# A change to a kernel

A Trainium2 kernel in raw Bass. Each change is traced through the code before it is run; then its result is given, and at the end why.

## The inputs

From the reference program:

~~~python
kernel_name = 'mk_xattn_ffn_d1_seqx_r2_4e2d91'
~~~

The reference program's inputs, by name, type and shape:

~~~text
x: float32 [8, 512, 2048]
ctx_4096: float32 [8, 512, 2048]
L0_xattn_Wt: float32 [512, 512]
L0_xattn_Wp: float32 [512, 512]
L0_xattn_Wg: float32 [512, 512]
L0_xattn_Wz: float32 [512, 64]
L0_xattn_gn_w: float32 [512]
L0_xattn_gn_b: float32 [512]
L0_ffn_up: float32 [16, 128, 512]
L0_ffn_down: float32 [16, 512, 128]
L0_ffn_perm: int32 [2048]
~~~

## The kernel

This version passes the check below. Parts that the changes do not touch are left out, as marked.

~~~python
from collections import Counter, defaultdict
from contextlib import ExitStack
import concourse.bass as bass
from concourse import mybir
F32 = mybir.dt.float32
F32R = mybir.dt.float32r
I32 = mybir.dt.int32
U32 = mybir.dt.uint32
ALU = mybir.AluOpType
ACT = mybir.ActivationFunctionType
AXIS = mybir.AxisListType
B = 8
C = 512
D = 2048
P = 128
NT = C // P
W = 512
NQ = D // W
ND = D // P
NM = 4
EPS = 1e-5
NRAW = 3
NFB = 6
TURN = [(15.9, 19.0, 22.3, 25.5)] + [(10.2, 15.0, 19.6, 24.2)] * 6
SBT = 5
UPS = (0, 2, 3)
S_EARLY = ([(-1 + 0.2 * dt, 0.5 + 0.2 * dt) for dt in range(4)],
           [(2.0, 2.5), (2.25, 2.75), (3.0, 3.25), (3.5, 3.75)])
S_LOAD = (-13, -10, -7, -2.8, -1, 3.2, 4.8, 6.8)
S_LATE = {4: 2.55, 5: 2.8, 6: 3.3, 7: 4.4}
def units(i):
    if i == 0:
        return []
    if i == 1:
        return [(h, [0]) for h in range(8, 16)]
    if i == 2:
        return [(h, [1]) for h in range(8, 16)] + [(h, [0, 1]) for h in range(4)]
    if i == 3:
        return [(h, [0, 1]) for h in range(4, 8)] + [(h, [2]) for h in range(8)]
    half = [8 * ((i + 1) % 2) + h for h in range(8)]
    ws = [(h, [i - 2, i - 1]) for h in half]
    if i == B - 1:
        rest = [8 + h for h in range(8)]
        ws += [(h, [i - 1]) for h in rest[:4]] + [(h, [i - 1, i]) for h in rest[4:]]
        ws += [(h, [i]) for h in range(ND) if h not in rest[4:]]
    return ws
class Counts:
    def __init__(self):
        self.n = Counter()
        self.at = {}
    def up(self, signal, *key, sem=None, by=1):
        sem = sem or signal
        assert (signal, *key) not in self.at, (signal, key)
        self.n[sem] += by
        self.at[(signal, *key)] = (sem, self.n[sem])
        return (sem, self.n[sem])
    def dma(self, signal, *key, sem=None, count=1):
        return self.up(signal, *key, sem=sem, by=16 * count)
def plan():
    n = Counts()
    at, order, free, slot = n.at, [], {}, {}
# ... lines 62 to 64 left out
    def put(t, stage, *a):
        tasks.append((t, len(tasks), stage, a))
    def take(*buffers):
        return [t for k in buffers for t in held.pop(k, [])]
    def give(token, *buffers):
        for k in buffers:
            held[k].append(token)
    def ring(what, size):
        k = nxt[what] % size
        nxt[what] += 1
        return k
    def banks(k):
        return ("PP", k, 0), ("PP", k, 1)
    def parts(i):
        return (1, 2) if i == 0 or i % 2 else (2, 1)
    def s_half(i, dt):
        k = (dt + 2 * (i == 1)) % 4
        return ("R", 0 if k < 2 else parts(i)[0], k % 2)
    def y_unit(i, q):
        u, v = parts(i)
        return u if q % 2 else v
    def load_s(i, j):
        k = slot["s", i, j] = ring("raw", NRAW)
        free["s", i, j] = take(("raw", k))
        n.dma("s", i, j, sem=f"raw{k}", count=2)
        order.append(("load_s", i, j))
    def s_hi(i, dt):
        free["shi", i, dt] = take(s_half(i, dt))
        slot["half", i, dt] = s_half(i, dt)[1:]
        give(n.up("shi", i, dt), ("raw", slot["s", i, dt // 2]))
        order.append(("s_hi", i, dt))
    def s_lo(i, dt):
        give(n.up("slo", i, dt), ("raw", slot["s", i, dt // 2]))
        order.append(("s_lo", i, dt))
    def s_mm(i, dt, c1):
        if dt == 0:
            free["sb", i, c1] = take(("PP", c1 // 2, c1 % 2))
        t = n.up("smm", i, dt, c1)
        if c1 == NT - 1:
            give(t, s_half(i, dt))
        order.append(("s_mm", i, dt, c1))
    def load_x(i, ct):
        free["x", i, ct] = take(("X", ct))
        n.dma("x", i, ct, sem=f"xin{ct}")
        order.append(("load_x", i, ct))
    def bn_x(i, ct, q):
        n.up("bn1", i, ct, q)
        order.append(("bn_x", i, ct, q))
    def aggr_x(i):
        for ct in range(NT):
            n.up("mv1", i, ct)
        free["nmu", i] = take(("nmu",))
        n.up("nmu", i)
        order.append(("aggr_x", i))
    def root_x(i):
        free["rs1", i] = take(("rs1",))
        n.up("ve1", i)
        n.up("rs1", i)
        order.append(("root_x", i))
    def load_c(i, q):
        k = slot["c", i, q] = ring("raw", NRAW)
        free["c", i, q] = take(("raw", k))
        n.dma("c", i, q, sem=f"raw{k}")
        order.append(("load_c", i, q))
    def y_hi(i, q):
        u = slot["y", i, q] = y_unit(i, q)
        free["yhi", i, q] = take(("R", u, 0), ("R", u, 1))
        give(n.up("yhi", i, q), ("raw", slot["c", i, q]))
        order.append(("y_hi", i, q))
    def y_lo(i, q):
        give(n.up("ylo", i, q), ("raw", slot["c", i, q]))
        order.append(("y_lo", i, q))
    def add_c(i, q, ct):
        give(n.up("xc", i, q, ct), ("raw", slot["c", i, q]))
        order.append(("add_c", i, q, ct))
    def sum_c(i):
        free["scol", i] = take(("scol",))
        n.up("sst", i, 0)
        n.up("sst", i, 1)
        order.append(("sum_c", i))
    def store_sum(i):
        give(n.dma("vs", i), ("scol",))
        order.append(("store_sum", i))
    def spread_sum(i):
        free["sb", i] = take(("FB", SBT))
        n.dma("sb", i, sem="sbt")
        order.append(("spread_sum", i))
    def s_fix(i, c1):
        t = n.up("sfix", i, c1)
        if c1 == NT - 1:
            give(t, ("FB", SBT), ("nmu",))
        order.append(("s_fix", i, c1))
    def s_evh(i, c1):
        if c1 == 0:
            free["sev", i] = take(("R", 0, 0), ("R", 0, 1))
        t = n.up("sevh", i, c1)
        give(t, ("PP", c1 // 2, c1 % 2))
        order.append(("s_evh", i, c1))
    def s_evl(i, c1):
        t = n.up("sevl", i, c1)
        give(t, ("PP", c1 // 2, c1 % 2))
        if c1 == NT - 1:
            give(t, ("rs1",))
        order.append(("s_evl", i, c1))
    def y_mm(i, q, ot):
        free["y", i, q, ot] = take(("PP", 2 + ot // 2, ot % 2))
        t = n.up("ymm", i, q, ot)
        if ot == NT - 1:
            give(t, ("R", slot["y", i, q], 0), ("R", slot["y", i, q], 1))
        order.append(("y_mm", i, q, ot))
    def y_ev(i, q, pr):
        free["z", i, q, pr] = take(("Z", q, 2 * pr), ("Z", q, 2 * pr + 1))
        give(n.up("yev", i, q, pr), *banks(2 + pr))
        order.append(("y_ev", i, q, pr))
    def bn_y(i, q, ot):
        n.up("bny", i, q, ot)
        order.append(("bn_y", i, q, ot))
    def aggr_y(i):
        free["mvy", i] = take(("mvy",))
        for ot in range(NT + 1):
            n.up("mvy", i, ot)
        order.append(("aggr_y", i))
    def load_wph(i):
        free["wphl", i] = take(("HX",))
        n.dma("wphl", i)
        order.append(("load_wph", i))
    def load_wpl(i):
        u = parts(i)[1]
        free["wpll", i] = take(("R", u, 0), ("R", u, 1))
        n.dma("wpll", i)
        order.append(("load_wpl", i))
    def load_wg(i):
        k = slot["wg", i] = slot["c", i, 3] if i in (2, 3) else ring("raw", NRAW)
        free["wg", i] = take(("raw", k))
        n.dma("wg", i, sem=f"raw{k}")
        order.append(("load_wg", i))
    def v_mm(i, ot):
        free["v", i, ot] = take(("PP", ot // 2, ot % 2))
        t = n.up("vmm", i, ot)
        if ot == NT - 1:
            u = parts(i)[1]
            give(t, ("HX",), ("R", 0, 0), ("R", 0, 1))
            give(t, *([("R", u, 0), ("R", u, 1)] if i else [("G", 0), ("G", 1)]))
        order.append(("v_mm", i, ot))
    def v_att(i, ot):
        if ot == 0:
            free["att", i] = take(("att",))
        t = n.up("att", i, ot)
        give(t, ("PP", ot // 2, ot % 2))
        if ot == NT - 1:
            give(t, ("raw", slot["wg", i]))
        order.append(("v_att", i, ot))
    def g_bank(i):
        return (3, 1) if i == 0 else (1, 1)
    def g_mean_mm(i):
        free["gm", i] = take(("PP", *g_bank(i)))
        give(n.up("gmm", i, 0), ("att",))
        order.append(("g_mean_mm", i))
    def g_mean(i):
        for what in ("gm", "diff", "square", "sum", "att"):
            t = n.up("gst", i, what)
        order.append(("g_mean", i))
    def g_var_mm(i):
        n.up("gmm", i, 1)
        order.append(("g_var_mm", i))
    def g_var_a(i):
        give(n.up("gst", i, "va"), ("PP", *g_bank(i)))
        n.up("gst", i, "vaa")
        order.append(("g_var_a", i))
    def g_root(i):
        n.up("gpw", i, 0)
        n.up("gpw", i, 1)
        order.append(("g_root", i))
    def g_var_b(i):
        free["A", i] = take(("A",))
        free["bc", i] = take(("bc",))
        for what in ("r", "A", "mA", "bc"):
            n.up("gst", i, what)
        order.append(("g_var_b", i))
    def mean_x1(i):
        free["nm1", i] = take(("nm1",))
        t = [n.up("nm1", i, k) for k in range(2)]
        give(t[0], ("mvy",))
        give(t[1], ("scol",))
        order.append(("mean_x1", i))
    def x1_piece(i, ct, hf):
        t = n.up("x1", i, ct, hf)
        give(t, ("X", ct))
        if (ct, hf) == (NT - 1, 1):
            give(t, ("A",))
        order.append(("x1_piece", i, ct, hf))
    def square_x1(i, ct, hf):
        k = 2 * ct + hf
        if k == 0:
            free["sq", i] = take(("sq",))
        if i < B - 1:
            free["sqj", i, k] = take(*banks(2 + k % 2))
        t = n.up("sq", i, ct, hf)
        if i < B - 1:
            give(t, *banks(2 + k % 2))
        order.append(("square_x1", i, ct, hf))
    def sum_sq(i):
        free["vr", i] = take(("vr",))
        give(n.up("vr", i), ("sq",))
        order.append(("sum_sq", i))
    def root_x1(i):
        free["sd", i] = take(("sd",))
        for k in range(3):
            t = n.up("rs2", i, k)
            if k == 0:
                give(t, ("vr",))
        order.append(("root_x1", i))
    def shift_x1(i):
        free["nm2", i] = take(("nm2",))
        n.up("nm2", i)
        t = n.up("mb", i)
        give(t, ("bc",), ("nm1",))
        order.append(("shift_x1", i))
    def store_sd(i):
        give(n.dma("vq", i, count=8), ("sd",))
        order.append(("store_sd", i))
    def spread_sd(i):
        free["sm", i] = take(("SM", i % 2))
        n.dma("sdmb", i, sem=f"sdmb{i % 2}")
        order.append(("spread_sd", i))
    def xln2(i, ct):
        t = n.up("xln2", i, ct)
        if ct == NT - 1:
            give(t, ("nm2",))
        order.append(("xln2", i, ct))
    def turn(i, q, ct):
        if ct == 0:
            if i < B - 1:
                fb, sm = [("FB", k) for k in range(4)], [("SM", k) for k in range(2)]
                slot["tb", i, q] = sm if i == 0 and q % 2 else fb
            else:
                slot["tb", i, q] = [("raw", ring("raw", NRAW))]
            free["tb", i, q] = take(*slot["tb", i, q])
        t = n.up("tr", i, q, ct)
        give(t, ("Z", q, ct))
        order.append(("turn", i, q, ct))
    def store_x(i, q):
        give(n.dma("xg", i, q, sem=f"xg{q}", count=4), *slot["tb", i, q])
        order.append(("store_x", i, q))
    def raw_w(h):
        if h > 7:
            return [("FB", 2 * (h % 2)), ("FB", 2 * (h % 2) + 1)]
        return [("raw", slot["c", 2 + h // 4, 2 - h // 2 % 2])]
    def load_raw(h):
        sem = f"rw{h % 2}" if h > 7 else f"rh{h}"
        free["rw", h] = take(*raw_w(h))
        n.dma("rw", h, sem=sem, count=2)
        slot["rw", h] = raw_w(h)[0], sem
        order.append(("load_raw", h))
    def w_hi(h):
        k = h % 2
        free["wsp", h] = take(("WW", k, 0), ("WW", k, 1))
        give(n.up("whi", h), *raw_w(h))
        order.append(("w_hi", h))
    def w_lo(h):
        give(n.up("wlo", h), *raw_w(h))
        order.append(("w_lo", h))
    def keep_w(h):
        give(n.dma("wk", h, sem=f"wk{h % 2}"), ("WW", h % 2, 0), ("WW", h % 2, 1))
        order.append(("keep_w", h))
    def load_w(w, h, j):
        k = w % 2
        free["w", w, j] = take(("WW", k, j))
        n.dma("w", w, j, sem=f"w{k}{j}")
        order.append(("load_w", w, h, j))
    def gather(f, b, h):
        k = f % NFB
        free["g", f] = take(("FB", k))
        n.dma("g", f, sem=f"fb{k}")
        order.append(("gather", f, b, h))
    def g_hi(f, b):
        free["ghi", f] = take(("G", f % 2))
        n.up("ghi", f)
        order.append(("g_hi", f, b))
    def g_lo(f, b):
        n.up("glo", f)
        order.append(("g_lo", f, b))
    def resid(f, b):
        n.up("rmul", f)
        give(n.up("radd", f), ("SM", b % 2))
        order.append(("resid", f, b))
    def up_mm(f, p, k, w):
        slot["up", f, p] = k
        free["up", f, p] = take(*banks(k))
        t = n.up("up", f, p)
        give(t, ("WW", w % 2, 0))
        if p:
            give(t, ("G", f % 2))
        order.append(("up_mm", f, p, w))
    def gelu(f, p, kk, i):
        s = kk % 3
        buf = ("HX",) if s == 2 else ("R", parts(i)[0], s)
        slot["h", f, p] = buf
        free["h", f, p] = take(buf)
        n.up("hhi", f, p)
        n.up("gelu", f, p)
        order.append(("gelu", f, p))
    def h_lo(f, p):
        give(n.up("hlo", f, p), *banks(slot["up", f, p]))
        order.append(("h_lo", f, p))
    def dn_mm(f, p, w):
        if p == 0:
            free["dn", f] = take(("PP", 1, f % 2))
        t = n.up("dn", f, p)
        give(t, slot["h", f, p], ("WW", w % 2, 1))
        order.append(("dn_mm", f, p, w))
    def add_r(f):
        give(n.up("rr", f), ("PP", 1, f % 2))
        order.append(("add_r", f))
    def scatter(f, b, h):
        k = f % NFB
        give(n.dma("sc", f, sem=f"sc{k}"), ("FB", k))
        order.append(("scatter", f, b, h))
    def constants():
        n.up("half", 0)
        n.up("half", 1)
        for k in range(3):
            n.up("avg", k)
        n.up("bd0")
        order.append(("constants",))
    def load_setup():
        n.dma("wt")
        for g in range(2 * NT):
            n.dma("wz", g)
        for what in ("perm", "gw", "gb"):
            n.dma(what)
        order.append(("load_setup",))
    def load_wp():
        k = slot["wp"] = ring("raw", NRAW)
        free["wp"] = take(("raw", k))
        n.dma("wp", sem=f"raw{k}")
        order.append(("load_wp",))
    def wp_hi():
        give(n.up("wph"), ("raw", slot["wp"]))
        order.append(("wp_hi",))
    def wp_lo():
        give(n.up("wpl"), ("raw", slot["wp"]))
        order.append(("wp_lo",))
    def keep_wp():
        give(n.dma("wpk", count=2), ("HX",), ("G", 0), ("G", 1))
        order.append(("keep_wp",))
    def fold_mm():
        for pr in range(2):
            t = n.up("wc", pr)
        for q in range(NQ):
            for ct in range(NT):
                give(t, ("Z", q, ct))
        order.append(("fold_mm",))
    def fold_hi(pr):
        n.up("wch", pr)
        order.append(("fold_hi", pr))
    def fold_lo(pr):
        give(n.up("wcl", pr), *banks(2 + pr))
        order.append(("fold_lo", pr))
    put(-20, constants)
    put(-1.5, load_setup)
    put(5.2, load_wp)
    put(8.0, wp_hi)
    put(8.1, wp_lo)
    put(9.5, keep_wp)
    put(4.5, fold_mm)
    for pr in range(2):
        put(5.5 + 0.1 * pr, fold_hi, pr)
        put(5.7 + 0.1 * pr, fold_lo, pr)
    for k, h in enumerate((10, 11, 12, 13, 14, 15, 8, 9)):
        t = 11 + 2.6 * k
        put(t, load_raw, h)
        put(t + 4, w_hi, h)
        put(t + 4.1, w_lo, h)
        put(t + 4.2, keep_w, h)
    base = [0, 36, 88] + [88 + 68 * k for k in range(1, B - 2)]
    f = 0
    w = 0
    w_used = {}
    kept = []
    for i in range(B):
        s0 = base[i]
        y0, v0, f0 = s0 + 16, s0 + 32, s0 + 36
        first = i == 0
        for k, h in enumerate(((), (), (2, 3, 0, 1), (6, 7, 4, 5))[i] if i < 4 else ()):
            put(y0 + (2.5, 5.2)[k // 2], load_raw, h)
            put(y0 + 5.6 + 1.8 * k, w_hi, h)
            put(y0 + 5.7 + 1.8 * k, w_lo, h)
            put(y0 + 5.8 + 1.8 * k, keep_w, h)
        for j in range(8):
            put(s0 + (S_LOAD[j] if i > 1 else 0.3 if (i, j) == (1, 2) else 2 * j - (5 if i or j else 10)), load_s, i, j)
        for dt in range(ND):
            t = s0 + (dt - 2.6 if i < 2 else dt - 4.4 if dt < 4 else S_LATE.get(dt, dt - 2.6))
            put(t, s_hi, i, dt)
            put(t + 0.2, s_lo, i, dt)
            for c1 in range(NT):
                put(s0 + (dt + 0.25 * c1 if i < 2 or dt > 3 else S_EARLY[c1 // 2][dt][c1 % 2]), s_mm, i, dt, c1)
        for q in range(NQ):
            for ct in range(NT):
                t = s0 + 2.2 + 3.3 * ct + 0.8 * q if i == 2 else s0 + (4 * q + ct) * 0.85 + 0.9
                t = 11.9 + 1.2 * q + 0.29 * ct if first else s0 + 9.3 + 1.6 * ct + 0.4 * q if i == 1 else t
                put(t, bn_x, i, ct, q)
        if first:
            for ct in range(NT):
                put(3 + 2 * ct, load_x, i, ct)
        put(y0 + 2, aggr_x, i)
        put(y0 + 2.1, root_x, i)
        late = 1.0 if i == 1 else 0
        for q, t in enumerate((s0 + 9, s0 + 11, s0 + 13, y0 + 1.5 + late)):
            put(t, load_c, i, q)
        put(y0 + (9 if i in (2, 3) else 2.5 + late), load_wg, i)
        for q, t in enumerate((y0 - 3, y0 + 0.4, y0 + 4.3, y0 + 8.3)):
            put(t, y_hi, i, q)
            put(t + 0.2, y_lo, i, q)
        for q, t in enumerate((y0 - 1, y0 + 1.2, y0 + 2.6, y0 + 4.6)):
            for ct in range(NT):
                put(t + 0.25 * ct + late, add_c, i, q, ct)
        put(y0 + 5.8 + late, sum_c, i)
        put(y0 + 5.9 + late, store_sum, i)
        put(y0 + 7.6 + late, spread_sum, i)
        for c1 in range(NT):
            put(y0 + 11.3 + 0.6 * c1, s_fix, i, c1)
            put(y0 + 11.5 + 0.6 * c1, s_evh, i, c1)
            put(y0 + 12.2 + 0.6 * c1, s_evl, i, c1)
# ... lines 489 to 496 left out
        if i:
            put(y0 + 1, load_wph, i)
            put(y0 + 12.1, load_wpl, i)
        for ot in range(NT):
            put(v0 + ot + (0.5 if i and ot == NT - 1 else 0), v_mm, i, ot)
            put(v0 + ot + (1.4 if i and ot == NT - 1 else 0.95), v_att, i, ot)
        put(v0 + 3.4, aggr_y, i)
        put(f0 + 1.2, g_mean_mm, i)
        put(f0 + 1.25, g_mean, i)
        put(f0 + 2.3, g_var_mm, i)
        put(f0 + 2.35, g_var_a, i)
        put(f0 + 2.4, g_root, i)
        put(f0 + (3.9 if first else 4.97), g_var_b, i)
        last = i == B - 1
        for k in range(8):
            ct, hf = k // 2, k % 2
            t = f0 + 5 + 0.8 * k if first else f0 + 7.95 + (1 if i == 1 else 1.33 if last else 2) * k
            put(t, x1_piece, i, ct, hf)
            put(t + 0.9 if first or last else base[i + 1] + 0.9 + 0.55 * k, square_x1, i, ct, hf)
            if hf and not last:
                put(base[2] - 1.5 + 3.3 * ct if i == 1 else t + 0.1, load_x, i + 1, ct)
        put(f0 + (4.1 if first else 5.1), mean_x1, i)
        e = f0 + 12 if first else f0 + 18.8 if last else base[i + 1] + 5.4
        put(e, sum_sq, i)
        put(e + 0.1, root_x1, i)
        put(e + 0.9, shift_x1, i)
        put(e + 1.2, store_sd, i)
        put(f0 + 30 if last else f0 + 29.5 if i == 0 else base[3] + 48.0 if i == 2 else e + 5, spread_sd, i)
        for ct in range(NT):
            put(e + 1.1 + (0.6 if first else 0.9) * ct, xln2, i, ct)
        for q in range(NQ):
            t = base[i + 1] + TURN[i][q] if not last else e + 4.9 + 1.5 * q
            for ct in range(NT):
                put(t + 0.25 * ct, turn, i, q, ct)
            put(t + 1, store_x, i, q)
        ws = units(i)
        gs = [(b, h, x) for x, (h, bs) in enumerate(ws) for b in bs]
        end = len(gs)
        for g, (b, h, x) in enumerate(gs):
            lead = f0 + 2 * g
            put(max(lead - 6, v0 - 3 if g == 0 else v0 - 1), gather, f, b, h)
            put(lead - (2.3 if g else 3.0), g_hi, f, b)
            put(lead - (2.1 if g else 2.8), g_lo, f, b)
            put(lead - 1.5, resid, f, b)
            for p in range(2):
# ... lines 542 to 545 left out
                if left < 3:
                    td = f0 + 2 * end + (-0.5 * left if last else (1.5, 0)[left - 1])
                put(tu, up_mm, f, p, UPS[(kk - 2 * end) % 3], w + x)
                put(tu + 0.6, gelu, f, p, kk, i)
                put(tu + 1.2, h_lo, f, p)
                put(td, dn_mm, f, p, w + x)
                w_used[w + x] = (tu + 0.55, td + 0.55)
            put(td + 0.45, add_r, f)
            put(td + 0.6, scatter, f, b, h)
            f += 1
        for x, (h, bs) in enumerate(ws):
            for j in range(2):
                if x < 2 and i in (1, 3):
                    kept.append((w + x, j, h))
                    continue
                t = w_used[w + x - 2][j]
                t = max(t, v0 if i == 2 else y0 + 7 + 2 * x) if x < 2 else t
                put(t, load_w, w + x, h, j)
        w += len(ws)
    for t, _, stage, a in sorted(tasks, key=lambda t: t[:2]):
        stage(*a)
    for x, j, h in kept:
        at["w", x, j] = at["wlo", h]
    return order, at, free, slot, n.n
class Passed:
    def __init__(self, engine, sems):
        self.engine, self.sems, self.seen = engine, sems, {}
    def wait_ge(self, sem, value):
        if self.seen.get(sem, 0) < value:
            self.seen[sem] = value
            self.engine.wait_ge(self.sems[sem], value)
def build(nc, *args):
    with ExitStack() as ctx:
        build_in(nc, ctx, *args)
def build_in(nc, ctx, x, cx, xT, cT, Wt, WpT, Wg, WzT, gnw, gnb, up, down, perm, outs):
    def sb(name, shape, dt=F32):
        return ctx.enter_context(nc.sbuf_tensor(name, shape, dt))
    def f32(ap):
        return ap.bitcast(F32)
    order, at, free, slot, total = plan()
    S = {name: ctx.enter_context(nc.semaphore("s_" + name)) for name in total}
    PP = [ctx.enter_context(nc.psum_tensor(f"PP{k}", [P, 2, 512], F32)) for k in range(4)]
    X = sb("X", [P, NT, D])
    Z = sb("Z", [P, NT, D])
    R = [sb(f"R{k}", [P, 8, 512], F32R) for k in range(3)]
    HX = sb("HX", [P, 4, 512], F32R)
    RAW = [sb(f"RAW{k}", [P, 4, 512]) for k in range(NRAW)]
    WC = sb("WC", [P, 2, NT, C], F32R)
    WW = [sb(f"WW{k}", [P, 4, 512], F32R) for k in range(2)]
    GG = sb("GG", [P, 4, 512], F32R)
    G = [GG[:, 2 * k:2 * k + 2, :] for k in range(2)]
    FB = sb("FB", [P, NFB, 512])
    SMM = sb("SMM", [P, 4, 512])
    SM = [SMM[:, 2 * k:2 * k + 2, :] for k in range(2)]
# ... lines 600 to 603 left out
    half = sb("half", [P, 2, NT])
# ... lines 605 to 622 left out
    xg_d = [nc.dram_tensor(f"xg_scratch{b}", [D, C], F32, kind="Internal") for b in range(B)]
    w_d = nc.dram_tensor("w_scratch", [ND, P, 4, 512], F32, kind="Internal")
    wp_d = nc.dram_tensor("wp_scratch", [P, 8, 512], F32, kind="Internal")
    vs_d = nc.dram_tensor("vs_scratch", [B, C], F32, kind="Internal")
    vq_d = nc.dram_tensor("vq_scratch", [B, 2, C], F32, kind="Internal")
    def cols(k):
        return slice(k * W, (k + 1) * W)
    def part(k):
        return slice(k * P, (k + 1) * P)
    def raw_tile(h):
        name, k = slot["rw", h][0]
        return FB[:, k:k + 2, :] if name == "FB" else RAW[k][:, 2 * (h % 2):2 * (h % 2) + 2, :]
    def s_bank(c1):
        return PP[c1 // 2][:, c1 % 2, :]
    def s_tile(i, dt, lo):
        u, h = slot["half", i, dt]
        return R[u][:, 4 * h + 2 * lo:4 * h + 2 * lo + 2, :]
    def s_raw(i, dt):
        return RAW[slot["s", i, dt // 2]][:].rearrange("p (w t) c -> p w t c", w=2)[:, :, dt % 2, :]
    def h_tile(f, p, lo):
        name, *k = slot["h", f, p]
        if name == "HX":
            return HX[:, 2 * lo:2 * lo + 2, :]
        return R[k[0]][:, 4 * k[1] + 2 * lo:4 * k[1] + 2 * lo + 2, :]
    def wpl_unit(i):
        return R[2 if i % 2 else 1] if i else GG
    def g_bank(i):
        return PP[3][:, 1, :] if i == 0 else PP[1][:, 1, :]
    def tb_tile(i, q):
        name, k = slot["tb", i, q][0]
        t = FB[:, 0:4, :] if name == "FB" else SMM[:] if name == "SM" else RAW[k][:]
        return t.rearrange("p a n -> p (a n)").rearrange("p (b c r) -> p b c r", b=16, c=4)
    def perm_of(h):
        return bass.IndirectOffsetOnAxis(ap=perm_sb[:, h:h + 1].bitcast(U32), axis=0)
    def tensor(eng):
        pe = Passed(eng, S)
        for stage, *a in order:
            if stage == "fold_mm":
                pe.wait_ge(*at["wt",])
                pe.wait_ge(*at["wz", 7])
                for ct in range(NT):
                    for ot in range(NT):
                        t = eng.matmul(PP[2 + ct // 2][:, ct % 2, part(ot)], Z[:, ot, part(ct)],
                                       Z[:, 0, 1024 + ot * P:1024 + (ot + 1) * P], start=True, stop=True)
                    if ct % 2:
# ... lines 668 to 749 left out
    def scalar(eng):
        act = Passed(eng, S)
        for stage, *a in order:
            if stage == "fold_hi":
                pr = a[0]
                act.wait_ge(*at["wc", pr])
                eng.copy(WC[:, 0, 2 * pr:2 * pr + 2, :], PP[2 + pr][:]).then_inc(S["wch"], 1)
            elif stage == "wp_hi":
                act.wait_ge(*at["wp",])
                eng.copy(HX[:], RAW[slot["wp"]][:]).then_inc(S["wph"], 1)
            elif stage == "s_hi":
                i, dt = a
                act.wait_ge(*at["s", i, dt // 2])
                for t in free["shi", i, dt]:
                    act.wait_ge(*t)
                eng.copy(s_tile(i, dt, 0), s_raw(i, dt)).then_inc(S["shi"], 1)
            elif stage == "y_hi":
                i, q = a
                act.wait_ge(*at["c", i, q])
                for t in free["yhi", i, q]:
                    act.wait_ge(*t)
                eng.copy(R[slot["y", i, q]][:, 0:4, :], RAW[slot["c", i, q]][:]).then_inc(S["yhi"], 1)
            elif stage == "y_ev":
                i, q, pr = a
                act.wait_ge(*at["ymm", i, q, 2 * pr + 1])
                for t in free["z", i, q, pr]:
                    act.wait_ge(*t)
                eng.copy(Z[:, 2 * pr:2 * pr + 2, cols(q)], PP[2 + pr][:]).then_inc(S["yev"], 1)
            elif stage == "s_evh":
                i, c1 = a
                act.wait_ge(*at["sfix", i, c1])
                act.wait_ge(*at["rs1", i])
                if c1 == 0:
                    for t in free["sev", i]:
                        act.wait_ge(*t)
                eng.activation(R[0][:, c1, :], s_bank(c1), ACT.Identity,
                               scale=rs[:, 0, c1:c1 + 1]).then_inc(S["sevh"], 1)
            elif stage == "square_x1":
                i, ct, hf = a
                k = 2 * ct + hf
                cs = slice(hf * 1024, (hf + 1) * 1024)
                act.wait_ge(*at["nm1", i, 1])
                act.wait_ge(*at["x1", i, ct, hf])
                if k == 0:
                    for t in free["sq", i]:
                        act.wait_ge(*t)
                if i < B - 1:
                    for t in free["sqj", i, k]:
                        act.wait_ge(*t)
                    junk = PP[2 + k % 2][:].rearrange("p a n -> p (a n)")
                else:
                    junk = X[:, ct, cs]
                eng.activation(junk, Z[:, ct, cs], ACT.Square, bias=nm1[:, 1, ct:ct + 1], scale=1.0,
                               accum_out=sq[:, ct, hf:hf + 1]).then_inc(S["sq"], 1)
            elif stage == "xln2":
                i, ct = a
                act.wait_ge(*at["rs2", i, 1])
                act.wait_ge(*at["nm2", i])
                act.wait_ge(*at["x1", i, ct, 1])
                eng.activation(Z[:, ct, :], Z[:, ct, :], ACT.Identity, bias=nm2[:, ct:ct + 1],
                               scale=rs[:, 1, ct:ct + 1]).then_inc(S["xln2"], 1)
            elif stage == "g_hi":
                f, b = a
                act.wait_ge(*at["g", f])
                for t in free["ghi", f]:
                    act.wait_ge(*t)
                eng.copy(G[f % 2][:, 0, :], FB[:, f % NFB, :]).then_inc(S["ghi"], 1)
            elif stage == "gelu":
                f, p = a
                act.wait_ge(*at["up", f, p])
                for t in free["h", f, p]:
                    act.wait_ge(*t)
                pp = PP[slot["up", f, p]]
                eng.activation(h_tile(f, p, 0), pp[:], ACT.Gelu).then_inc(S["hhi"], 1)
                eng.activation(pp[:], pp[:], ACT.Gelu).then_inc(S["gelu"], 1)
    def vector(eng):
        dve = Passed(eng, S)
        for stage, *a in order:
            if stage == "constants":
                eng.memset(half[:, 0, :], -0.5).then_inc(S["half"], 1)
                eng.memset(half[:, 1, :], 0.5).then_inc(S["half"], 1)
                eng.memset(avg[:], 0.0).then_inc(S["avg"], 1)
                dve.wait_ge(*at["avg", 0])
# ... lines 833 to 835 left out
            elif stage == "fold_lo":
                pr = a[0]
                dve.wait_ge(*at["wch", pr])
                eng.tensor_tensor(WC[:, 1, 2 * pr:2 * pr + 2, :], PP[2 + pr][:],
                                  f32(WC[:, 0, 2 * pr:2 * pr + 2, :]), ALU.subtract).then_inc(S["wcl"], 1)
            elif stage == "bn_x":
                i, ct, q = a
                dve.wait_ge(*at["x", i, ct])
                eng.bn_stats(bn1[:, ct, 6 * q:6 * q + 6], X[:, ct, cols(q)]).then_inc(S["bn1"], 1)
            elif stage == "aggr_x":
                i = a[0]
# ... lines 847 to 883 left out
            elif stage == "s_fix":
                i, c1 = a
                dve.wait_ge(*at["smm", i, ND - 1, c1])
                dve.wait_ge(*at["sb", i])
                dve.wait_ge(*at["nmu", i])
# ... lines 889 to 898 left out
            elif stage == "bn_y":
                i, q, ot = a
                dve.wait_ge(*at["yev", i, q, ot // 2])
                eng.bn_stats(bny[:, ot, 6 * q:6 * q + 6], Z[:, ot, cols(q)]).then_inc(S["bny"], 1)
            elif stage == "aggr_y":
                i = a[0]
# ... lines 905 to 913 left out
            elif stage == "v_att":
                i, ot = a
                dve.wait_ge(*at["vmm", i, ot])
                dve.wait_ge(*at["wg", i])
                if ot == 0:
                    for t in free["att", i]:
                        dve.wait_ge(*t)
                eng.tensor_tensor_reduce(out=s_bank(ot), in0=s_bank(ot), in1=RAW[slot["wg", i]][:, ot, :], scale=1.0,
                                         scalar=0.0, op0=ALU.mult, op1=ALU.add,
                                         accum_out=am[:, 0, ot:ot + 1]).then_inc(S["att"], 1)
# ... lines 924 to 994 left out
            elif stage == "turn":
                i, q, ct = a
                dve.wait_ge(*at["xln2", i, ct])
                if ct == 0:
                    for t in free["tb", i, q]:
                        dve.wait_ge(*t)
                eng.transpose(tb_tile(i, q)[:, :, ct, :],
                              Z[:, ct, cols(q)].rearrange("p (b j) -> p b j", j=32)).then_inc(S["tr"], 1)
            elif stage == "g_lo":
                f, b = a
# ... lines 1005 to 1018 left out
    def gpsimd(eng):
        pool = Passed(eng, S)
        for stage, *a in order:
            if stage == "wp_lo":
                pool.wait_ge(*at["wph",])
                eng.tensor_tensor(GG[:], RAW[slot["wp"]][:], f32(HX[:]), ALU.subtract).then_inc(S["wpl"], 1)
            elif stage == "load_raw":
                h = a[0]
                for t in free["rw", h]:
                    pool.wait_ge(*t)
                eng.dma_start(raw_tile(h)[:, 0, :], up[h]).then_inc(S[slot["rw", h][1]], 16)
                eng.dma_start(raw_tile(h)[:, 1, :].rearrange("p (t d) -> p t d", t=NM),
                              down[h].rearrange("(t p) d -> p t d", p=P)).then_inc(S[slot["rw", h][1]], 16)
            elif stage == "w_hi":
                h = a[0]
                pool.wait_ge(*at["rw", h])
                for t in free["wsp", h]:
                    pool.wait_ge(*t)
# ... lines 1037 to 1047 left out
            elif stage == "root_x":
# ... lines 1049 to 1051 left out
                pool.wait_ge(*at["ve1", i])
                pool.wait_ge(*at["half", 1])
                for t in free["rs1", i]:
                    pool.wait_ge(*t)
                eng.tensor_tensor(rs[:, 0, :], ve[:, 0, :], half[:, 0, :], ALU.pow).then_inc(S["rs1"], 1)
            elif stage == "root_x1":
                i = a[0]
# ... lines 1059 to 1061 left out
                if i:
                    pool.wait_ge(*at["xln2", i - 1, NT - 1])
                eng.tensor_tensor(rs[:, 1, :], ve[:, 1, :], half[:, 0, :], ALU.pow).then_inc(S["rs2"], 1)
                for t in free["sd", i]:
                    pool.wait_ge(*t)
                eng.tensor_tensor(sd[:, 0, :], ve[:, 1, :], half[:, 1, :], ALU.pow).then_inc(S["rs2"], 1)
            elif stage == "g_root":
                i = a[0]
                pool.wait_ge(*at["gst", i, "vaa"])
                eng.tensor_scalar(ve[:, 2, :], sm[:, 4, :], EPS, None, ALU.add).then_inc(S["gpw"], 1)
                pool.wait_ge(*at["gpw", i, 0])
                eng.tensor_tensor(rs[:, 2, :], ve[:, 2, :], half[:, 0, :], ALU.pow).then_inc(S["gpw"], 1)
            elif stage == "gather":
                f, b, h = a
                for t in free["g", f]:
                    pool.wait_ge(*t)
                for q in range(NQ):
                    pool.wait_ge(*at["xg", b, q])
                pool.wait_ge(*at["perm",])
                eng.indirect_dma_start(out=FB[:, f % NFB, :], out_offset=None, in_=xg_d[b][:, :],
                                       in_offset=perm_of(h)).then_inc(S[f"fb{f % NFB}"], 16)
            elif stage == "store_x":
                i, q = a
                pool.wait_ge(*at["tr", i, q, NT - 1])
                for r in range(4):
                    eng.dma_start(
                        xg_d[i][cols(q), part(r)].rearrange("(b j) c -> j b c", j=32),
                        tb_tile(i, q)[32 * r:32 * r + 32].rearrange("j b c r -> j b (c r)")).then_inc(S[f"xg{q}"], 16)
            elif stage == "resid":
                f, b = a
                pool.wait_ge(*at["ghi", f])
                pool.wait_ge(*at["glo", f])
                pool.wait_ge(*at["sdmb", b])
                eng.tensor_tensor(FB[:, f % NFB, :], FB[:, f % NFB, :], SM[b % 2][:, 0, :],
                                  ALU.mult).then_inc(S["rmul"], 1)
                pool.wait_ge(*at["rmul", f])
                eng.tensor_tensor(FB[:, f % NFB, :], FB[:, f % NFB, :], SM[b % 2][:, 1, :],
                                  ALU.add).then_inc(S["radd"], 1)
            elif stage == "scatter":
# ... lines 1101 to 1104 left out
    def sync(eng):
        sp = Passed(eng, S)
        for stage, *a in order:
            if stage == "load_setup":
                eng.dma_start(Z[:, :, 0:C], Wt.rearrange("(t p) c -> p t c", p=P)).then_inc(S["wt"], 16)
                sp.wait_ge(*at["bd0",])
                for g in range(2 * NT):
                    r = 64 * (g % 2)
# ... lines 1113 to 1116 left out
            elif stage == "load_wp":
                for t in free["wp"]:
                    sp.wait_ge(*t)
                eng.dma_start(RAW[slot["wp"]][:], WpT.rearrange("(t p) o -> p t o", p=P)).then_inc(
                    S[f"raw{slot['wp']}"], 16)
            elif stage == "keep_wp":
                sp.wait_ge(*at["wph",])
                sp.wait_ge(*at["wpl",])
                eng.dma_start(wp_d[:, 0:4, :], f32(HX[:])).then_inc(S["wpk"], 16)
                eng.dma_start(wp_d[:, 4:8, :], f32(GG[:])).then_inc(S["wpk"], 16)
            elif stage == "load_s":
                i, j = a
                k = slot["s", i, j]
                for t in free["s", i, j]:
                    sp.wait_ge(*t)
                rows = slice(256 * j, 256 * (j + 1))
                eng.dma_start(RAW[k][:, 0:2, :], xT[i, rows, :].rearrange("(p t) c -> p t c", t=2)).then_inc(
                    S[f"raw{k}"], 16)
                eng.dma_start(RAW[k][:, 2:4, :], cT[i, rows, :].rearrange("(p t) c -> p t c", t=2)).then_inc(
                    S[f"raw{k}"], 16)
            elif stage == "load_x":
                i, ct = a
                for t in free["x", i, ct]:
                    sp.wait_ge(*t)
                eng.dma_start(X[:, ct, :], x[i, part(ct), :]).then_inc(S[f"xin{ct}"], 16)
            elif stage == "load_c":
                i, q = a
                k = slot["c", i, q]
                for t in free["c", i, q]:
                    sp.wait_ge(*t)
                eng.dma_start(RAW[k][:], cx[i, :, cols(q)].rearrange("(t p) d -> p t d", p=P)).then_inc(
                    S[f"raw{k}"], 16)
            elif stage == "load_wg":
                k = slot["wg", a[0]]
                for t in free["wg", a[0]]:
                    sp.wait_ge(*t)
                eng.dma_start(RAW[k][:], Wg.rearrange("(t p) o -> p t o", p=P)).then_inc(S[f"raw{k}"], 16)
            elif stage == "load_wph":
                for t in free["wphl", a[0]]:
                    sp.wait_ge(*t)
                sp.wait_ge(*at["wpk",])
                eng.dma_start(f32(HX[:]), wp_d[:, 0:4, :]).then_inc(S["wphl"], 16)
            elif stage == "load_wpl":
                for t in free["wpll", a[0]]:
                    sp.wait_ge(*t)
                sp.wait_ge(*at["wpk",])
                eng.dma_start(f32(wpl_unit(a[0])[:, 0:4, :]), wp_d[:, 4:8, :]).then_inc(S["wpll"], 16)
            elif stage == "load_w":
                w, h, j = a
                for t in free["w", w, j]:
                    sp.wait_ge(*t)
                sp.wait_ge(*at["wk", h])
                eng.dma_start(f32(WW[w % 2][:, 2 * j:2 * j + 2, :]), w_d[h, :, 2 * j:2 * j + 2, :]).then_inc(
                    S[f"w{w % 2}{j}"], 16)
            elif stage == "store_sum":
                i = a[0]
                sp.wait_ge(*at["sst", i, 1])
                eng.dma_start(vs_d[i].rearrange("(p t) -> p t", p=P), scol[:, 1, :]).then_inc(S["vs"], 16)
            elif stage == "spread_sum":
                i = a[0]
                sp.wait_ge(*at["vs", i])
                for t in free["sb", i]:
                    sp.wait_ge(*t)
                eng.dma_start(FB[:, SBT, :], vs_d[i].partition_broadcast(P)).then_inc(S["sbt"], 16)
            elif stage == "store_sd":
                i = a[0]
                sp.wait_ge(*at["rs2", i, 2])
                sp.wait_ge(*at["mb", i])
                for k in range(2):
                    for r in range(4):
# ... lines 1187 to 1189 left out
            elif stage == "spread_sd":
                i = a[0]
                sp.wait_ge(*at["vq", i])
                for t in free["sm", i]:
                    sp.wait_ge(*t)
                eng.dma_start(SM[i % 2].rearrange("p k c -> p (k c)"),
                              vq_d[i].rearrange("k c -> (k c)").partition_broadcast(P)).then_inc(
# ... lines 1197 to 1207 left out
def kernel(x, ctx_4096, L0_xattn_Wt, L0_xattn_Wp, L0_xattn_Wg, L0_xattn_Wz, L0_xattn_gn_w, L0_xattn_gn_b,
# ... lines 1209 to 1221 left out
    for name, a in ins.items():
        a = np.ascontiguousarray(a)
        arrays["in_" + name] = a
        args.append(nc.dram_tensor("in_" + name, a.shape, mybir.dt.from_np(a.dtype), kind="ExternalInput").ap())
    args.append([nc.dram_tensor(f"out_{b}", (2048, 512), F32, kind="ExternalOutput").ap() for b in range(8)])
# ... lines 1227 to 1232 left out
~~~

## The check

Each version is built for the chip and then run in the instruction-level simulator with its race detector on. The run must end, and the outputs must be finite and agree with the reference within bounds. A version can fail by a data race, a semaphore race, a deadlock, NaN or inf, wrong values, a read of memory that it has not written, or a refusal by the build. The simulator fills memory that was never written with NaN and refuses most reads of bytes that still belong to an earlier tile.

## Change 1, to the kernel above

~~~diff
--- before.py
+++ after.py
@@ -27,22 +27,21 @@
 S_EARLY = ([(-1 + 0.2 * dt, 0.5 + 0.2 * dt) for dt in range(4)],
            [(2.0, 2.5), (2.25, 2.75), (3.0, 3.25), (3.5, 3.75)])
 S_LOAD = (-13, -10, -7, -2.8, -1, 3.2, 4.8, 6.8)
+S_FIRST = ((-5.9, -4.9, -3.9, -2.9), (-9.9, -7.9, -5.9, -3.9))
 S_LATE = {4: 2.55, 5: 2.8, 6: 3.3, 7: 4.4}
 def units(i):
     if i == 0:
         return []
     if i == 1:
         return [(h, [0]) for h in range(8, 16)]
+    half = [8 * (i % 2) + h for h in range(8)]
     if i == 2:
-        return [(h, [1]) for h in range(8, 16)] + [(h, [0, 1]) for h in range(4)]
-    if i == 3:
-        return [(h, [0, 1]) for h in range(4, 8)] + [(h, [2]) for h in range(8)]
-    half = [8 * ((i + 1) % 2) + h for h in range(8)]
+        half = half[6:] + half[:6]
     ws = [(h, [i - 2, i - 1]) for h in half]
     if i == B - 1:
-        rest = [8 + h for h in range(8)]
-        ws += [(h, [i - 1]) for h in rest[:4]] + [(h, [i - 1, i]) for h in rest[4:]]
-        ws += [(h, [i]) for h in range(ND) if h not in rest[4:]]
+        rest = [8 * ((i + 1) % 2) + h for h in range(8)]
+        ws += [(h, [i - 1]) for h in rest[:6]] + [(h, [i - 1, i]) for h in rest[6:]]
+        ws += [(h, [i]) for h in range(ND) if h not in rest[6:]]
     return ws
 class Counts:
     def __init__(self):
@@ -86,6 +85,8 @@
     def load_s(i, j):
         k = slot["s", i, j] = ring("raw", NRAW)
         free["s", i, j] = take(("raw", k))
+        if (i, j) == (0, 0):
+            n.dma("sfirst", count=2)
         n.dma("s", i, j, sem=f"raw{k}", count=2)
         order.append(("load_s", i, j))
     def s_hi(i, dt):
@@ -194,7 +195,7 @@
         n.dma("wpll", i)
         order.append(("load_wpl", i))
     def load_wg(i):
-        k = slot["wg", i] = slot["c", i, 3] if i in (2, 3) else ring("raw", NRAW)
+        k = slot["wg", i] = slot["c", i, 3] if i == 2 else ring("raw", NRAW)
         free["wg", i] = take(("raw", k))
         n.dma("wg", i, sem=f"raw{k}")
         order.append(("load_wg", i))
@@ -307,11 +308,12 @@
         give(n.dma("xg", i, q, sem=f"xg{q}", count=4), *slot["tb", i, q])
         order.append(("store_x", i, q))
     def raw_w(h):
-        if h > 7:
-            return [("FB", 2 * (h % 2)), ("FB", 2 * (h % 2) + 1)]
-        return [("raw", slot["c", 2 + h // 4, 2 - h // 2 % 2])]
+        if 4 <= h < 8:
+            return [("raw", slot["c", 2, 1 + h // 2 % 2])]
+        k = 2 * (h % 2) if h > 7 else 4
+        return [("FB", k), ("FB", k + 1)]
     def load_raw(h):
-        sem = f"rw{h % 2}" if h > 7 else f"rh{h}"
+        sem = f"rh{h}" if 4 <= h < 8 else f"rw{h % 2 if h > 7 else 2}"
         free["rw", h] = take(*raw_w(h))
         n.dma("rw", h, sem=sem, count=2)
         slot["rw", h] = raw_w(h)[0], sem
@@ -422,21 +424,27 @@
         give(n.up("wcl", pr), *banks(2 + pr))
         order.append(("fold_lo", pr))
     put(-20, constants)
-    put(-1.5, load_setup)
-    put(5.2, load_wp)
+    put(3.2, load_setup)
+    put(5.3, load_wp)
     put(8.0, wp_hi)
     put(8.1, wp_lo)
     put(9.5, keep_wp)
-    put(4.5, fold_mm)
+    put(9.5, fold_mm)
     for pr in range(2):
-        put(5.5 + 0.1 * pr, fold_hi, pr)
-        put(5.7 + 0.1 * pr, fold_lo, pr)
-    for k, h in enumerate((10, 11, 12, 13, 14, 15, 8, 9)):
-        t = 11 + 2.6 * k
+        put(10.5 + 0.1 * pr, fold_hi, pr)
+        put(10.7 + 0.1 * pr, fold_lo, pr)
+    for k in range(8):
+        t = 15 + 2.6 * k
+        put(t, load_raw, 8 + k)
+        put(t + 4, w_hi, 8 + k)
+        put(t + 4.1, w_lo, 8 + k)
+        put(t + 4.2, keep_w, 8 + k)
+    for h in range(4):
+        t = 38 + 4 * h
         put(t, load_raw, h)
-        put(t + 4, w_hi, h)
-        put(t + 4.1, w_lo, h)
-        put(t + 4.2, keep_w, h)
+        put(t + 2.6, w_hi, h)
+        put(t + 2.7, w_lo, h)
+        put(t + 2.8, keep_w, h)
     base = [0, 36, 88] + [88 + 68 * k for k in range(1, B - 2)]
     f = 0
     w = 0
@@ -446,7 +454,7 @@
         s0 = base[i]
         y0, v0, f0 = s0 + 16, s0 + 32, s0 + 36
         first = i == 0
-        for k, h in enumerate(((), (), (2, 3, 0, 1), (6, 7, 4, 5))[i] if i < 4 else ()):
+        for k, h in enumerate((4, 5, 6, 7) if i == 2 else ()):
             put(y0 + (2.5, 5.2)[k // 2], load_raw, h)
             put(y0 + 5.6 + 1.8 * k, w_hi, h)
             put(y0 + 5.7 + 1.8 * k, w_lo, h)
@@ -454,7 +462,7 @@
         for j in range(8):
             put(s0 + (S_LOAD[j] if i > 1 else 0.3 if (i, j) == (1, 2) else 2 * j - (5 if i or j else 10)), load_s, i, j)
         for dt in range(ND):
-            t = s0 + (dt - 2.6 if i < 2 else dt - 4.4 if dt < 4 else S_LATE.get(dt, dt - 2.6))
+            t = s0 + (dt - 2.6 if i < 2 else S_FIRST[i > 2][dt] if dt < 4 else S_LATE.get(dt, dt - 2.6))
             put(t, s_hi, i, dt)
             put(t + 0.2, s_lo, i, dt)
             for c1 in range(NT):
@@ -462,17 +470,17 @@
         for q in range(NQ):
             for ct in range(NT):
                 t = s0 + 2.2 + 3.3 * ct + 0.8 * q if i == 2 else s0 + (4 * q + ct) * 0.85 + 0.9
-                t = 11.9 + 1.2 * q + 0.29 * ct if first else s0 + 9.3 + 1.6 * ct + 0.4 * q if i == 1 else t
+                t = 11 + 1.9 * ct + 0.3 * q if first else s0 + 9.3 + 1.6 * ct + 0.4 * q if i == 1 else t
                 put(t, bn_x, i, ct, q)
         if first:
             for ct in range(NT):
-                put(3 + 2 * ct, load_x, i, ct)
+                put(6.2 + 2 * ct, load_x, i, ct)
         put(y0 + 2, aggr_x, i)
         put(y0 + 2.1, root_x, i)
         late = 1.0 if i == 1 else 0
         for q, t in enumerate((s0 + 9, s0 + 11, s0 + 13, y0 + 1.5 + late)):
             put(t, load_c, i, q)
-        put(y0 + (9 if i in (2, 3) else 2.5 + late), load_wg, i)
+        put(y0 + (9 if i == 2 else 2.5 + late), load_wg, i)
         for q, t in enumerate((y0 - 3, y0 + 0.4, y0 + 4.3, y0 + 8.3)):
             put(t, y_hi, i, q)
             put(t + 0.2, y_lo, i, q)
@@ -506,26 +514,26 @@
         put(f0 + 2.3, g_var_mm, i)
         put(f0 + 2.35, g_var_a, i)
         put(f0 + 2.4, g_root, i)
-        put(f0 + (3.9 if first else 4.97), g_var_b, i)
+        put(f0 + (3.9 if first else 5.25), g_var_b, i)
         last = i == B - 1
         for k in range(8):
             ct, hf = k // 2, k % 2
-            t = f0 + 5 + 0.8 * k if first else f0 + 7.95 + (1 if i == 1 else 1.33 if last else 2) * k
+            t = f0 + 5 + 0.8 * k if first else f0 + 7.25 + (1.2 if i == 1 else 1.33 if last else 2) * k
             put(t, x1_piece, i, ct, hf)
-            put(t + 0.9 if first or last else base[i + 1] + 0.9 + 0.55 * k, square_x1, i, ct, hf)
+            put(t + (0.9 if first else 1.2) if first or last else base[i + 1] + 0.9 + 0.55 * k, square_x1, i, ct, hf)
             if hf and not last:
                 put(base[2] - 1.5 + 3.3 * ct if i == 1 else t + 0.1, load_x, i + 1, ct)
-        put(f0 + (4.1 if first else 5.1), mean_x1, i)
-        e = f0 + 12 if first else f0 + 18.8 if last else base[i + 1] + 5.4
+        put(f0 + (4.1 if first else 5.26), mean_x1, i)
+        e = f0 + 12 if first else f0 + 18.4 if last else base[i + 1] + 5.4
         put(e, sum_sq, i)
         put(e + 0.1, root_x1, i)
         put(e + 0.9, shift_x1, i)
         put(e + 1.2, store_sd, i)
-        put(f0 + 30 if last else f0 + 29.5 if i == 0 else base[3] + 48.0 if i == 2 else e + 5, spread_sd, i)
+        put(f0 + 30 if last else f0 + 29.5 if i == 0 else e + 5, spread_sd, i)
         for ct in range(NT):
-            put(e + 1.1 + (0.6 if first else 0.9) * ct, xln2, i, ct)
+            put(e + 1.1 + (0.6 if first else 1.8 if last else 0.9) * ct, xln2, i, ct)
         for q in range(NQ):
-            t = base[i + 1] + TURN[i][q] if not last else e + 4.9 + 1.5 * q
+            t = base[i + 1] + TURN[i][q] if not last else e + 7.6 + 1.5 * q
             for ct in range(NT):
                 put(t + 0.25 * ct, turn, i, q, ct)
             put(t + 1, store_x, i, q)
@@ -555,11 +563,11 @@
             f += 1
         for x, (h, bs) in enumerate(ws):
             for j in range(2):
-                if x < 2 and i in (1, 3):
+                if x < 2 and i == 2:
                     kept.append((w + x, j, h))
                     continue
-                t = w_used[w + x - 2][j]
-                t = max(t, v0 if i == 2 else y0 + 7 + 2 * x) if x < 2 else t
+                t = w_used[w + x - 2][j] if w + x > 1 else 0
+                t = max(t, y0 + 7 + 2 * x) if x < 2 else t
                 put(t, load_w, w + x, h, j)
         w += len(ws)
     for t, _, stage, a in sorted(tasks, key=lambda t: t[:2]):
@@ -652,6 +660,10 @@
         name, k = slot["tb", i, q][0]
         t = FB[:, 0:4, :] if name == "FB" else SMM[:] if name == "SM" else RAW[k][:]
         return t.rearrange("p a n -> p (a n)").rearrange("p (b c r) -> p b c r", b=16, c=4)
+    def tb_part(i, q, r):
+        return tb_tile(i, q)[32 * r:32 * r + 32].rearrange("j b c r -> j b (c r)")
+    def xg_rows(i, q, r):
+        return xg_d[i][cols(q), part(r)].rearrange("(b j) c -> j b c", j=32)
     def perm_of(h):
         return bass.IndirectOffsetOnAxis(ap=perm_sb[:, h:h + 1].bitcast(U32), axis=0)
     def tensor(eng):
@@ -759,7 +771,7 @@
                 eng.copy(HX[:], RAW[slot["wp"]][:]).then_inc(S["wph"], 1)
             elif stage == "s_hi":
                 i, dt = a
-                act.wait_ge(*at["s", i, dt // 2])
+                act.wait_ge(*(at["s", i, dt // 2] if (i, dt) != (0, 0) else at["sfirst",]))
                 for t in free["shi", i, dt]:
                     act.wait_ge(*t)
                 eng.copy(s_tile(i, dt, 0), s_raw(i, dt)).then_inc(S["shi"], 1)
@@ -1080,13 +1092,11 @@
                 pool.wait_ge(*at["perm",])
                 eng.indirect_dma_start(out=FB[:, f % NFB, :], out_offset=None, in_=xg_d[b][:, :],
                                        in_offset=perm_of(h)).then_inc(S[f"fb{f % NFB}"], 16)
-            elif stage == "store_x":
+            elif stage == "store_x" and a[0] < B - 1:
                 i, q = a
                 pool.wait_ge(*at["tr", i, q, NT - 1])
                 for r in range(4):
-                    eng.dma_start(
-                        xg_d[i][cols(q), part(r)].rearrange("(b j) c -> j b c", j=32),
-                        tb_tile(i, q)[32 * r:32 * r + 32].rearrange("j b c r -> j b (c r)")).then_inc(S[f"xg{q}"], 16)
+                    eng.dma_start(xg_rows(i, q, r), tb_part(i, q, r)).then_inc(S[f"xg{q}"], 16)
             elif stage == "resid":
                 f, b = a
                 pool.wait_ge(*at["ghi", f])
@@ -1130,6 +1140,12 @@
                 for t in free["s", i, j]:
                     sp.wait_ge(*t)
                 rows = slice(256 * j, 256 * (j + 1))
+                if (i, j) == (0, 0):
+                    for t, sem in enumerate((S["sfirst"], S[f"raw{k}"])):
+                        for e, src in enumerate((xT, cT)):
+                            eng.dma_start(RAW[k][:, 2 * e + t, :],
+                                          src[i, rows, :].rearrange("(p t) c -> p t c", t=2)[:, t, :]).then_inc(sem, 16)
+                    continue
                 eng.dma_start(RAW[k][:, 0:2, :], xT[i, rows, :].rearrange("(p t) c -> p t c", t=2)).then_inc(
                     S[f"raw{k}"], 16)
                 eng.dma_start(RAW[k][:, 2:4, :], cT[i, rows, :].rearrange("(p t) c -> p t c", t=2)).then_inc(
@@ -1146,6 +1162,11 @@
                     sp.wait_ge(*t)
                 eng.dma_start(RAW[k][:], cx[i, :, cols(q)].rearrange("(t p) d -> p t d", p=P)).then_inc(
                     S[f"raw{k}"], 16)
+            elif stage == "store_x" and a[0] == B - 1:
+                i, q = a
+                sp.wait_ge(*at["tr", i, q, NT - 1])
+                for r in range(4):
+                    eng.dma_start(xg_rows(i, q, r), tb_part(i, q, r)).then_inc(S[f"xg{q}"], 16)
             elif stage == "load_wg":
                 k = slot["wg", a[0]]
                 for t in free["wg", a[0]]:
~~~

### Trace

1. Hunks in order:
- `S_FIRST` gives start times of `s_hi`, and `units` redistributes (chunk, batch) work.
- `load_s` adds the semaphore `sfirst`.
- `load_wg` uses the c slot only for i=2.
- `raw_w`/`load_raw` move h 0..3 to FB 4,5 on `rw2`, and h 4..7 to the c(2,1), c(2,2) slots.
- Setup, fold, split, `s_hi`, `bn_x`, `load_x`, `x1`, `sum_sq`, `spread_sd`, `xln2` and `turn` times move.
- `kept` applies only at i=2.
- `tb_part`/`xg_rows` are helpers.
- `s_hi(0,0)` waits `sfirst`; load (0,0) becomes four DMAs.
- `store_x` of batch 7 moves to sync.

2. Does `units` cover everything?
- i=1: 8..15 for b0. i=2: 6,7,0..5 for b0,b1. i=3: 8..15 for b1,b2. i=4: 0..7 for b2,b3. i=5: 8..15 for b3,b4. i=6: 0..7 for b4,b5. i=7: 8..15 for b5,b6.
- Then 0..5 for [6], 6 and 7 for [6,7], and the 14 others for [7].
- Each batch gets 16 chunks. The last list has 16+6+4+14 = 40 entries, the same as before, so the f parities hold.

3. First load. `for t, sem in enumerate((S["sfirst"], S[f"raw{k}"]))` writes RAW0 rows 0,2 with sfirst +32, and rows 1,3 with raw0 +32. `n.dma("sfirst", count=2)` gives 32. `s_raw(0,0)` selects rows 0 and 2, and `s_raw(0,1)` selects 1 and 3 under raw0≥32. Each wait asks for the full sum of its own increments. The next user of RAW0 waits for the shi and slo tokens.

4. Early raw ring. s(0,0..5) take slots 0,1,2,0,1,2, the last at t=5. `load_wp` at 5.3 takes slot 0, whose s(0,3) readers end at 4.6. s(0,6) at 7 takes slot 1, released at 6.6. s(0,7) at 9 takes slot 2, released at 8.6. Tokens exist when `take` runs.

5. Setup and fold. `load_setup` at 3.2 waits on bd0 from -20. `fold_mm` at 9.5 waits wt and wz. The fold evacuations end at 10.8, while the first `y_hi` is at 13. The y_mm times are omitted; they cannot usefully precede that input. PP2 and PP3 have no earlier user.

6. Splits.
- h 8..15 load at 15..33.2 into FB 0..3, and `w_lo(15)` is at 37.3. The first `turn` is at 36+15.9=51.9.
- h 0..3 load FB 4,5 at 38,42,46,50; each `w_lo` is 2.7 later, before the next load. `s_fix(0)` leaves FB 5 at 29.1, and `spread_sum(1)` comes at 60.6.
- `rw2` rises 32 per load, and each load waits for the previous whi/wlo tokens, so no two are in flight together.
- `raw_tile(0)` gives FB[:,4:6], matching `raw_w`.

7. h 4..7. `1 + h // 2 % 2` gives c(2,1) for 4,5 and c(2,2) for 6,7. The c(2,1) readers end at y0+1.95, with the load at y0+2.5. The c(2,2) readers end at y0+4.5, with the load at y0+5.2. The pair fills separate RAW halves, and the second load follows the first's waits on the same queue. The next ring user of those slots is s(3,0) at 143, after `w_lo(7)` at 115.1. wg(2) reuses c(2,3) at y0+9, after y_lo at 8.5. wg(3) takes the c(3,1) slot at y0+2.5, after 1.95.

8. WW. Weights 0,1 load at 59 and 61, after `keep_w(3)` at 52.8. Their tokens ask for wk0=96 and wk1=96, so the older wk(8) value is already seen. At i=2, w=8,9 hold h=6,7 in WW0, WW1. `w_hi` puts them there by h%2, and they are the last split, so `at["w", 8, j] = at["wlo", 6]` names the right data. Load w=10 waits keep_w(6) and the matmuls of w=8.

9. `S_FIRST`. For i=3, s_hi runs at -9.9,-7.9,-5.9,-3.9 against loads at -13 and -10. The load at -2.8 reuses slot j=0, released at -7.7. For i=2 that release is -4.7, and slot j=1 is released at -2.7 before the load at -1. R0 and R[parts(i)[0]] are free: the previous gelu uses the other unit and HX, and v_mm is long finished.

10. SM. `spread_sd(2)` at 166.4 overwrites SM0, and the last b0 residual is about 152.5. `spread_sd(7)` at f0+30 follows the last b5 residual, at most f0+28.5; b7 is first used near f0+44.5.

11. `store_x` of batch 7 on sync. Could its xg increments meet the wait for batch 6 at 448? Pool gathers of b=6 near f0-3 wait for all four xg values. DVE processes g_lo for such an f before `turn(7,...)` at f0+26, and sync waits `at["tr", 7, q, 3]`. Increments of batch 6 are therefore complete first. Gathers of b7 wait 512. `turn(7,3)` reuses q=0's RAW and waits its xg token. An fp32 copy without cast is legal on this queue.

12. Tail. `xln2(7,3)` is at e+6.5 and `turn` at e+7.6. The last x1 is f0+16.56, the last square f0+17.76, and `sum_sq` f0+18.4. For i=1 x1 ends at 87.65, before the square at 88.9.

13. `bn_x` for i=0 is now 11+1.9ct+0.3q. Item (ct=3,q=0) lands at 16.7, while `add_c(0,0,3)` is at 15.75; formerly it was 12.77. The last one, 17.6, still precedes `aggr_x` at 18. If `add_c` updates X in place, the order matters. On Pool with a wait for bn1 it closes, and nothing DVE runs in between needs that add. On DVE it would read changed X, or hang on its own later increment. The `add_c` lines are omitted and its engine is not shown, so no fault can be established.

14. The printed buffers and semaphores close. The riskiest new access visible is batch 7's `store_x` on sync, closed by `sp.wait_ge(*at["tr", i, q, NT - 1])` together with the earlier gathers. The unseen `add_c` order of step 13 leaves real doubt; the forecast is a pass.

Verdict before the run: it passes the check (chance of passing: 64 in 100).

### Result

The version failed with a data race.

~~~text
RaceCondition: Single-core race (core 0)
READ(X) without proper synchronization with prior op WRITE(X) which is DVE instruction #44, but this READ is only synchronized with DVE instructions through #28.
Prior Instruction I-12035 : DVE TENSOR_TENSOR_REDUCE_ADD_ADD wait:S[s_xin3]>=16 out=[dt.float32@X_set+6144:[[8192, 128], [1, 512]], dt.float32@sxc_set+12:[[16, 128], [1, 1]]] in=[dt.float32@X_set+6144:[[8192, 128], [1, 512]], dt.float32@RAW0_set+1536:[[2048, 128], [1, 512]], 0, 1] isa_opcode=174 verify=True op_name=TENSOR_TENSOR_REDUCE_ADD_ADD rd1_en=True subdim=0 shape=CustomDveShape.TTSS imm2=0.0 row=1 perf_max=0 stateful=False 
Current Instruction I-12038 : DVE BNStats out=[dt.float32@bn1_set+72:[[96, 128], [1, 6]]] in=[dt.float32@X_set+6144:[[8192, 128], [1, 512]]]  update:S[s_bn1]++1
~~~

## Trying a fix

Step 13 found this. DVE #44, the prior WRITE(X) at `X_set+6144` after `s_xin3>=16`, matches `add_c(0,0,3)` at 15.75; BNStats into `bn1_set+72` is `bn_x(0,3,0)` at 16.7, synchronized only through #28. Statistics must precede the in-place add, so that item has to move below 15.

~~~diff
--- before.py
+++ after.py
@@ -471,5 +471,5 @@
             for ct in range(NT):
                 t = s0 + 2.2 + 3.3 * ct + 0.8 * q if i == 2 else s0 + (4 * q + ct) * 0.85 + 0.9
-                t = 11 + 1.9 * ct + 0.3 * q if first else s0 + 9.3 + 1.6 * ct + 0.4 * q if i == 1 else t
+                t = 11 + 1.3 * ct + 0.3 * q if first else s0 + 9.3 + 1.6 * ct + 0.4 * q if i == 1 else t
                 put(t, bn_x, i, ct, q)
         if first:
~~~

`bn_x(0,3,0)` moves to 14.9, before every `add_c`; the last item is 15.8, before `add_c(0,1,0)` at 17.2. The order stays ct-major, so (3,3) remains last for `aggr_x`. `load_x(0,3)` at 12.2 still precedes its reader, so no wait circle appears. Batches 1 to 7 already read each column block before its add. A fault later in the run may still be hidden, chiefly in the left-out lines. Chance of passing: 83 in 100.

The patched version stopped with an error in the simulator.

~~~text
RuntimeError: Attempt to update semaphore #165 s_xg0 but it's being used by a software dma
~~~

### A second try, on top of the first

The first race is gone: no DVE conflict on X is reported, and another fault that it hid now shows. `s_xg0` counts the `store_x` DMAs that Pool issues for batches 0 to 6, four of 16 each, 448 in all. The change moved batch 7 to sync, whose DMAs are generated in hardware, but left `S[f"xg{q}"]` on them. The simulator refuses that update on a semaphore in use by a software DMA. The same holds for xg1 to xg3. The move can stay if batch 7 gets four semaphores of its own, in the plan and at the sync issue together. Gathers and the `turn` that reuses a RAW slot follow by `at` and token. The other printed semaphores, such as `rw2`, `rh4` to `rh7`, `sfirst` and `raw0`, have one issuing queue each.

~~~diff
--- before.py
+++ after.py
@@ -306,5 +306,6 @@
         order.append(("turn", i, q, ct))
     def store_x(i, q):
-        give(n.dma("xg", i, q, sem=f"xg{q}", count=4), *slot["tb", i, q])
+        sem = f"xg{q}" if i < B - 1 else f"xl{q}"
+        give(n.dma("xg", i, q, sem=sem, count=4), *slot["tb", i, q])
         order.append(("store_x", i, q))
     def raw_w(h):
@@ -1167,5 +1168,5 @@
                 sp.wait_ge(*at["tr", i, q, NT - 1])
                 for r in range(4):
-                    eng.dma_start(xg_rows(i, q, r), tb_part(i, q, r)).then_inc(S[f"xg{q}"], 16)
+                    eng.dma_start(xg_rows(i, q, r), tb_part(i, q, r)).then_inc(S[f"xl{q}"], 16)
             elif stage == "load_wg":
                 k = slot["wg", a[0]]
~~~

Each `xl{q}` receives four increments of 16 from sync alone, and the plan records 64, so gathers of batch 7 wait for all four stores. Pool's `xg{q}` ends at 448. The semaphores are made from `total`, so the new names exist. Four more must fit the 256 of the core; xg0 is number 165 and roughly forty follow it, so they should. What remains is a fault in the tail after the first batch 7 store, which has not yet run. Chance of passing: 87 in 100.

The patched version passed the check.

The run confirms both cures: the statistics now precede the in-place add, and batch 7's stores count on semaphores of their own. It was not run on a chip, and which margin is needed was not tested. The first cause's "has to move below 15" asks too much, since any time before 15.75 restores the order. The build also shows that the four new semaphores fit. Only the 1.9 spacing and the shared `xg` are given up; both moves stay.

## Why change 1 failed

The branch of `add_c` is left out, but the first message shows a vector add with the same columns of X as input and output. `add_c` thus writes its sum back into X, so program order on the vector queue decides which data the statistics see. Before the change, 11.9 + 0.29·3 = 12.77 kept the read ahead of the add.

The rule comes from the message, and the Trainium skill's VectorE page agrees that DRAIN does not make a same-engine read-after-write safe. A wait between the add and the read would not mend this version: the statistics of those columns would be taken over x plus context.

The second rule comes from the second message: a semaphore that software DMAs count on may not also be updated by the sync queue's DMAs. Counts that add up do not lift it. Before the change Pool issued every `store_x`, so each `xg` had one kind of DMA.

The trace in hindsight. Step 13 found the exact inversion and then dropped it: "The `add_c` lines are omitted and its engine is not shown, so no fault can be established." Printed code narrows both unknowns.

`add_c` calls no `take` and names no destination buffer, while X is released only by `x1_piece`, which points to an update in place. The scalar branches are printed without it. The short gap after `w_hi` in `gpsimd` must already hold the rest of that branch, and probably `w_lo` and `keep_w`. The long gap between `aggr_x` and `s_fix` in `vector` is the likely home.

The step's escape, a Pool add that waits for bn1, was supposed and not supported. Even a vector add that waited for that count would not pass. The older times keep `bn_x(i,3,0)` ahead of `add_c(i,0,3)` in every batch, for example 14.1 against 16.75 (from s0) at i=1.

Step 10 has a small slip: 152.5 is the last b1 residual of i=2, and the last b0 one is at 124 + 28 - 1.5 = 150.5, so its conclusion stands.

Step 11 checked the order and the counts of the shared `xg` semaphores, but not which kind of DMA updates them. The first try's run refused exactly that, and so did not bear out the clearance that step 14 gives to batch 7's `store_x`. The patched version gives batch 7 its own `xl` semaphores.

To carry over. When start times that fix a queue's program order are moved, compare each moved read with every in-place update of the same columns, and place an omitted stage by elimination among the engines before leaving an inversion open. When a DMA moves to another queue, check also that no software DMA uses its semaphore.
